# A change to a kernel

A Trainium2 kernel in raw Bass. Each change is traced through the code before it is run; then its result is given, and at the end why.

## The inputs

From the reference program:

~~~python
kernel_name = 'mk_conv_seq_d4_conv_nchw512_r2_53d69e'
~~~

The reference program's inputs, by name, type and shape:

~~~text
x: float32 [8, 256, 32, 32]
L0_conv_concepts: float32 [128, 32]
L0_conv_w_theta: float32 [32, 256]
L0_conv_w_phi: float32 [32, 256]
L0_conv_w_g: float32 [32, 256]
L0_conv_w_o: float32 [256, 32]
L0_conv_gamma_sa: float32 []
L0_conv_gamma_moca: float32 []
L1_conv_conv_w: float32 [10, 256]
L1_conv_conv_b: float32 [10]
L1_conv_lin1_w: float32 [40, 10]
L1_conv_lin2_w: float32 [10, 40]
L1_conv_gamma: float32 [1]
L2_conv_gn_scale: float32 [256]
L2_conv_gn_bias: float32 [256]
L2_conv_w_qkv: float32 [768, 256]
L2_conv_b_qkv: float32 [768]
L2_conv_w_proj: float32 [256, 256]
L2_conv_b_proj: float32 [256]
L3_conv_norm_w: float32 [256]
L3_conv_norm_b: float32 [256]
L3_conv_qkv_w: float32 [768, 256]
L3_conv_qkv_b: float32 [768]
L3_conv_proj_w: float32 [256, 256]
L3_conv_proj_b: float32 [256]
~~~

## The kernel

This version passes the check below. Parts that the changes do not touch are left out, as marked.

~~~python
from contextlib import ExitStack
import concourse.bass as bass
from concourse import mybir
B, C, N, P = 8, 256, 1024, 128
CT = C // P
HALF = 512
MT = N // P
D = 32
H = P // D
K = 10
STEPS = 2 * MT
EXPS = H * STEPS
BANKS = 3
POOL_TILES = (0, 1, 2, 4, 5)
POOL_SUMS = len(POOL_TILES) - 1
FIRST_SUMMED = 3
INVERT_AT = 2
SPREAD_AT = 5
NHEAD = C // D
EPS = 1e-5
QK_COLS = CT * 2 * 2 * P
V_COLS = CT * C
P_COLS = CT * C
W3_COLS = CT * 3 * C
PAIRS = 8
TOK = 8
QUARTER = N // 4
UNITS = 8
FRONT_UNITS = ((), (0, 1), (2,), (3,), (4,), (5,), (6, 7), ())
class Tally:
    def __init__(self, banks=BANKS):
        self.base, self.k, self.banks, self.first = 0, 0, banks, 0
    def add(self, n=1):
        self.k += n
        return self.base + self.k
    def now(self):
        return self.base + self.k
    def slot(self):
        return self.first + (self.k - 1) % self.banks
    def restart(self, banks, first=0):
        self.base, self.k, self.banks, self.first = self.base + self.k, 0, banks, first
    def enter(self, turn, per):
        self.start, self.per = self.base + self.k, per
        self.base, self.k = self.start + turn * per, 0
    def leave(self, turns):
        assert self.k == self.per
        self.base, self.k = self.start + turns * self.per, 0
def wait(eng, sem, value):
    if isinstance(value, int) and value <= 0:
        return
    eng.wait_ge(sem, value)
def wait_apart(eng, sem, value, passed):
    if isinstance(value, int) and value <= 0:
        return
    eng.wait_ge(sem, value)
    if not isinstance(value, int):
        eng.sem_inc(passed, 1)
DVE_SHARE = {"v": 7, "post": 6, "stats": 25, "gn": 6, "qk": 15, "max": 6, "spread": 6}
# ... lines 59 to 88 left out
AFTER = [("reread", 0), ("add", 0, 0), ("encode", 0), ("concepts", 0), ("add", 0, 1), ("softmax", 0),
# ... lines 90 to 92 left out
START = []
# ... lines 94 to 96 left out
def after_jobs():
    jobs = [[] for _ in range(STEPS)]
    jobs[2].append(("spread", -1))
    jobs[MT + SPREAD_AT].append(("spread", 0))
    for n, stage in enumerate(AFTER[:-H]):
        jobs[3 + n // 2].append(stage)
    return jobs
def first_jobs():
    maxima = [("max", h, t, half) for h in range(H) for t in range(MT) for half in range(2)]
    jobs = {("concepts", 1): [("stats",)], ("softmax", 1): [("gn", 0)], ("turn", 1): [("gn", 1)],
            ("add", 1, 0): [("qk", n // 2, n % 2, 0) for n in range(4)],
            ("add", 1, 1): [("v", 0), ("v", 1)]}
    for stage, n in ((("classes",), 4), (("norms",), 6), (("pool",), 2), (("hidden",), 3), (("gates",), 4),
                     (("regate",), 2), (("write", 0), 6), (("write", 1), 6), (("write", 2), 6),
                     (("write", 3), 6)):
        jobs[stage] = maxima[:n]
        maxima = maxima[n:]
    return jobs, maxima + [("qk", n // 2, n % 2, 1) for n in range(4)]
def program(nc, x, w_l0, w_o, concepts, concepts_t, gammas, conv_w, conv_wt, conv_b, lin1_t, lin2_t,
            qk_pack, v_pack, p_pack, w3_pack, b3_row, p3_pack, masks, consts, out):
    f32, f32r, bf16 = mybir.dt.float32, mybir.dt.float32r, mybir.dt.bfloat16
    ALU, ACT, AX = mybir.AluOpType, mybir.ActivationFunctionType, mybir.AxisListType
# ... lines 119 to 121 left out
    with ctx:
        def sb(name, shape, dt=f32):
            return ctx.enter_context(nc.sbuf_tensor(name, shape, dt))
        def sem(name):
            return ctx.enter_context(nc.semaphore(name))
        X = sb("X", [P, B, CT, N])
        QS = [sb(f"QS{i}", [3 * D + 2, H, N], f32r) for i in range(2)]
        KS = [sb(f"KS{i}", [3 * D + 2, H, N], f32r) for i in range(2)]
        HI = sb("HI", [P, 2, N], f32r)
        LO = sb("LO", [P, 2, N], f32r)
        VT = [sb(f"VT{i}", [P, MT, P]) for i in range(2)]
        PR = sb("PR", [P, 4, 2 * HALF])
        ACC = sb("ACC", [P, 2, 2 * HALF])
        OHU = [sb(f"OHU{i}", [P, 2, HALF]) for i in range(2)]
        OH = [[OHU[i][:, h, :] for h in range(2)] for i in range(2)]
        RC = sb("RC", [P, HALF])
        R16 = sb("R16", [P, HALF // D])
        MX = sb("MX", [P, H, MT, 2])
        NM = sb("NM", [P, H, MT])
        NMH = sb("NMH", [P, H, MT], f32r)
        NML = sb("NML", [P, H, MT], f32r)
        ONES = sb("ONES", [P, P])
        XIN, XRES, XN = X[:, 0], X[:, 1], X[:, 2]
        WREG = X[:, 3].rearrange("p t n -> p (t n)")
        WREG2 = X[:, 4].rearrange("p t n -> p (t n)")
        WREG3 = X[:, 6].rearrange("p t n -> p (t n)")
        WQK_ALL = WREG[:, 0:QK_COLS + 8]
        WQK = WQK_ALL[:, 0:QK_COLS].rearrange("p (t u w c) -> p t u w c", t=CT, u=2, w=2)
        BQK = WQK_ALL[:, QK_COLS:QK_COLS + 4].rearrange("p (u w) -> p u w", u=2)
        GNS = WQK_ALL[:, QK_COLS + 4:QK_COLS + 6]
        GNB = WQK_ALL[:, QK_COLS + 6:QK_COLS + 8]
        V_AT = QK_COLS + P
        WV_ALL = WREG[:, V_AT:V_AT + V_COLS + C]
        WV = WV_ALL[:, 0:V_COLS].rearrange("p (t c) -> p t c", t=CT)
        BV = WV_ALL[:, V_COLS:V_COLS + C]
        WP_ALL = WREG2[:, 0:P_COLS + CT]
        WP = WP_ALL[:, 0:P_COLS].rearrange("p (t c) -> p t c", t=CT)
        BP = WP_ALL[:, P_COLS:P_COLS + CT]
# ... lines 160 to 167 left out
        TWO = slice(3 * D, 3 * D + 2)
        B3 = WREG2[TWO, P_COLS + 8:P_COLS + 8 + C]
        MASKS = WREG2[0:TOK, P_COLS + 8 + C:P_COLS + 8 + C + P + 64]
        DEEP = [PR[:, n, :] for n in range(4)] + [X[:, b, n, :] for b in (5, 7) for n in range(2)]
        def exps(i, s, pair):
            return DEEP[(2 * s + pair) % (4 if i is None else 8)]
        QD = [X[:, 3].rearrange("p t n -> p (t n)").rearrange("p (n h) -> p n h", h=NHEAD),
              X[:, 5].rearrange("p t n -> p (t n)").rearrange("p (n h) -> p n h", h=NHEAD)]
        KD = [HI.rearrange("p a n -> p (a n)").bitcast(f32).rearrange("p (g n) -> p g n", g=NHEAD),
              X[:, 7].rearrange("p t n -> p (t n)").rearrange("p (g n) -> p g n", g=NHEAD)]
        LOV = LO.rearrange("p a n -> p (a n)").bitcast(f32).rearrange("p (i c) -> p i c", c=C)
        VTV = [VT[n].rearrange("p m c -> p (m c)").rearrange("p (i c) -> p i c", c=C) for n in range(2)]
        VC = [[LOV[:, i, :] for i in range(MT)], [VTV[i // 4][:, i % 4, :] for i in range(MT)]]
        PV = [PR[:, 2 * n:2 * n + 2, :].rearrange("p a q -> p (a q)") for n in range(2)]
        M3 = sb("M3", [P, PAIRS * 4])
        R3 = sb("R3", [P, 2, PAIRS * 4])
        OT = ACC[:, :, :]
        MA = sb("MA", [TOK, P], bf16)
        MB = sb("MB", [TOK, HALF], bf16)
        ONE2 = KS[0][:, 0, 0:P]
        BZ = KS[0][:, 0, P:P + C]
        BN6 = sb("BN6", [P, CT, 2, 6])
        MV = sb("MV", [P, CT, 2])
        MG = sb("MG", [P, CT])
        DEV = sb("DEV", [P, CT])
        S2 = sb("S2", [P, CT])
        VE = sb("VE", [P, CT])
        RSTD = sb("RSTD", [P, CT])
        GA = sb("GA", [P, CT])
        GT = sb("GT", [P, CT])
        GB = sb("GB", [P, CT])
        MHALF = sb("MHALF", [P, CT])
        CST = sb("CST", [P, 4 * P + H])
        IDENT, GROUP, BLOCK, BMASK = (CST[:, 0:P], CST[:, P:2 * P], CST[:, 2 * P:3 * P], CST[:, 3 * P:3 * P + H])
        SPREAD = CST[:, 3 * P + H:4 * P + H]
        WL0 = sb("WL0", [P, CT, 3 * D])
        WO = sb("WO", [P, H, C])
        CON = sb("CON", [P, D])
        CONT = sb("CONT", [P, H, P])
        GAM = sb("GAM", [P, 3])
        CW = sb("CW", [P, C])
        CW3 = sb("CW3", [P, C])
        CWT = sb("CWT", [P, CT, D])
        CB = sb("CB", [P, 1])
        L1T = sb("L1T", [P, 4 * K])
        L2T = sb("L2T", [4 * K, D])
        ZB = sb("ZB", [P, P])
        RW = sb("RW", [P, 1])
        RWS = sb("RWS", [P, 1])
        WORK = [(HI.rearrange("p a n -> p (a n)").bitcast(f32), LO.rearrange("p a n -> p (a n)").bitcast(f32)),
                (PR[:, 0:2, :].rearrange("p a n -> p (a n)"), PR[:, 2:4, :].rearrange("p a n -> p (a n)"))]
        LATC = [OHU[g].rearrange("p h q -> p (h q)") for g in range(2)]
        LAT = [VT[g].rearrange("p t c -> p (t c)") for g in range(2)]
        ENC = sb("ENC", [P, HALF])
        E = [WORK[g][0].rearrange("p (j q) -> p j q", q=P) for g in range(2)]
        PT = [WORK[g][1].rearrange("p (j q) -> p j q", q=HALF) for g in range(2)]
        OM = [WORK[g][0][:, 0:N] for g in range(2)]
        SQ = [WORK[g][0][:, N:2 * N] for g in range(2)]
        NRM = [WORK[g][1][:, 0:N] for g in range(2)]
        NRI = [WORK[g][1][:, N:2 * N] for g in range(2)]
        PRB = LAT
        CW4 = [LATC[g].rearrange("p (j c) -> p j c", j=H) for g in range(2)]
        CM4 = sb("CM4", [P, 4, H])
        CS = sb("CS", [P, 4 * H])
        CR = sb("CR", [P, 4 * H])
        POOLED = sb("POOLED", [P, 1])
        PM = sb("PM", [P, H])
        HID = sb("HID", [4 * K, H])
        ZE = sb("ZE", [P, 1])
        RG = sb("RG", [P, 1])
        S4 = ctx.enter_context(nc.psum_tensor("S4", [P, 4, HALF], f32))
        RB = ctx.enter_context(nc.psum_tensor("RB", [P, 2, HALF], f32))
        AV = ctx.enter_context(nc.psum_tensor("AV", [P, HALF], f32))
        SUM = ctx.enter_context(nc.psum_tensor("SUM", [P, HALF], f32))
        ST = S4[:, 0:BANKS, :]
        RING = [S4[:, BANKS, :], RB[:, 0, :], RB[:, 1, :]]
        FRONT = RB[:, 0, :]
        CP = [SUM[:, C * n:C * n + C].rearrange("p (r j g) -> p r j g", r=PAIRS, j=4) for n in range(2)]
        O3 = [ENC[:, C * n:C * n + C] for n in range(2)]
        B3N = CW3[TWO, :]
        SC = [WO[:, n, :].rearrange("p (r j g) -> p r j g", r=PAIRS, j=4) for n in range(2)]
        PTK = WO[:, 2:4, :].rearrange("p s (h j g) -> p s h j g", h=NHEAD, j=4)
        x_in = [sem(f"x_in{b}") for b in range(2)]
        w_first = sem("w_first")
        cst_in = sem("cst_in")
        w_in = sem("w_in")
        zeroed = sem("zeroed")
        scaled = sem("scaled")
# ... lines 256 to 296 left out
        v_full3 = sem("v_full3")
        v_kept3 = sem("v_kept3")
        s_full3 = sem("s_full3")
        s_used3 = sem("s_used3")
        s_ready3 = sem("s_ready3")
        e_done3 = sem("e_done3")
        p_ready3 = sem("p_ready3")
        p_in3 = sem("p_in3")
        pv_pool3 = sem("pv_pool3")
        o_ready3 = sem("o_ready3")
        tr_done3 = sem("tr_done3")
        ot_done3 = sem("ot_done3")
        block = ctx.enter_context(nc.Block())
        def iteration(i, window, tallies, turns=None):
            u = 2 * i + 2
            last = isinstance(i, int) and i == B - 1
            first = isinstance(i, int) and i == 0
            window(u, 0, window_jobs(post=not first, prep=not last, gn=not last), i)
            window(u + 1, 1, window_jobs(prep=not last, nxt=not last, gn=last), i)
        RING_PER = 2 + 2 + 4 + 2 + 4 + 64 + 2 + 2 + 4 + 64
        TURNS = B - 2
        TILES = MT * B
        P_DMAS = 2 * PAIRS
        def tokens(n):
            i = n % MT
            first = QUARTER * (i % 4) + P * (i // 4)
            return slice(first, first + P)
        def super_tile(ap, st):
            return ap.rearrange("p (j u) -> p j u", u=QUARTER)[:, :, P * st:P * st + P]
        def front_bank(b, unit):
            return S4[:, unit % 4, :] if b == 0 else FRONT
        def quarters(ap):
            return ap.rearrange("p (j u) -> p j u", u=P)
        @block.sync
        def _(sp):
            def load(dst, src, s):
                sp.dma_start(dst, src).then_inc(s, 16)
            def stacks(u, par):
                wait_apart(sp, stage_ready, u + 1, passed)
                wait(sp, st_full, EXPS * (u - 1))
                for h in range(H):
                    rows = slice(D * h, D * h + D)
                    for j, (q, k) in enumerate(((HI, HI), (LO, HI), (HI, LO))):
                        load(QS[par][D * j:D * j + D, h, :].bitcast(f32), q[rows, 0, :].bitcast(f32), stk[h])
                        load(KS[par][D * j:D * j + D, h, :].bitcast(f32), k[rows, 1, :].bitcast(f32), stk[h])
            def rows(u, par):
                for h in range(H):
                    wait(sp, negmax_ready, H * u + h + 1)
                    for r, src in ((3 * D, NMH), (3 * D + 1, NML)):
                        load(QS[par][r:r + 1, h, :].rearrange("o (p t) -> o p t", t=MT).bitcast(f32),
                             src[:, h, :].bitcast(f32), rows_in[h])
# ... lines 348 to 352 left out
            load(CON[:, :], concepts, w_in)
            sp.wait_ge(zeroed, 1)
            load(CWT[:, :, 0:K], conv_wt.rearrange("(t p) o -> p t o", p=P), w_in)
            load(L2T[:, 0:K], lin2_t, w_in)
# ... lines 357 to 368 left out
            for g in range(2):
                sp.wait_ge(x_final, g + 1)
                for b in range(H * g, H * g + H):
                    load(out_d[b], X[:, b], x_out)
                if g == 0:
                    sp.wait_ge(x_out, 16 * H)
                    load(XIN, out_d[0], xin_in)
                    load(WQK_ALL, qk_pack, wqk_in)
# ... lines 377 to 379 left out
            def sp_iteration(i):
                u = 2 * i + 2
                first, last = isinstance(i, int) and i == 0, isinstance(i, int) and i == B - 1
                wait_apart(sp, xn_ready, CT * (i + 1), passed)
                load(XIN, out_d[(i + 1) % B] if isinstance(i, int) else out_d[bass.ds(i + 1, 1)][0], xin_in)
                stacks(u + 1, 1)
                if first:
                    sp.wait_ge(x_out, 16 * B)
                    load(WP_ALL, p_pack, wp_in)
                    load(P3_ALL, p3_pack, w3_in)
# ... lines 390 to 392 left out
                if not first:
                    wait_apart(sp, y_ready, i, passed)
                    load(out_d[i - 1] if isinstance(i, int) else out_d[bass.ds(i - 1, 1)][0], XRES, y_out)
                rows(u + 1, 1)
                if not last:
                    stacks(u + 2, 0)
                wait_apart(sp, y_out, 16 * i, passed)
                load(XRES, out_d[i] if isinstance(i, int) else out_d[bass.ds(i, 1)][0], xres_in)
                if not last:
                    rows(u + 2, 0)
            sp_iteration(0)
            with sp.Fori(1, B - 1) as i:
                sp_iteration(i)
            sp_iteration(B - 1)
            sp.wait_ge(y_ready, B)
            load(out_d[B - 1], XRES, y_out)
            sp.wait_ge(y_out, 16 * B)
            load(XRES, out_d[0], xres_in)
            def next_xin(b):
                sp.wait_ge(xn_ready, CT * (B + b))
                load(XIN, out_d[b], xin_in)
            def share(b, st):
                S = 2 * b + st
                sp.wait_ge(p_ready3, S + 1)
                if b > 0:
                    sp.wait_ge(pv_pool3, MT * (b - 1) + 4 * st + 4)
                for g in range(PAIRS):
                    cg, pair = g // PAIRS, g % PAIRS
                    load(PTK[TOK * g:TOK * g + TOK, st].rearrange("t h j g -> t (h j g)"),
                         SC[st][64 * cg:64 * cg + 64, pair].rearrange("p j g -> p (j g)"), p_in3)
            def store(b):
                sp.wait_ge(y_ready, B + b + 1)
                load(out_d[b], XRES, y_out)
                if b < B - 1:
                    sp.wait_ge(y_out, 16 * (B + b + 1))
                    load(XRES, out_d[b + 1], xres_in)
            next_xin(1)
# ... lines 430 to 436 left out
            store(B - 1)
            sp.wait_ge(y_out, 16 * 2 * B)
        @block.tensor
        def _(pe):
# ... lines 441 to 443 left out
            def bank():
                wait(pe, ring_free, ring.add() - ring.banks)
                return RING[ring.slot()]
            def all_read():
                wait(pe, ring_free, ring.now())
            def qk_l0(g, which, half):
                dst = bank()
                for t in range(CT):
                    for j in range(H):
                        last = mm(dst[D * j:D * j + D, :], WL0[:, t, D * which:D * which + D],
                                  X[:, H * g + j, t, HALF * half:HALF * half + HALF],
                                  start=(t == 0), stop=(t == CT - 1))
                last.then_inc(ring_full, 1)
            def v_l0(g, part):
                qk_l0(g, 2, part)
                all_read()
                dst = bank()
                for m in range(4):
                    last = nc.tensor.transpose(dst[:, P * m:P * m + P], ENC[:, P * m:P * m + P], IDENT)
                last.then_inc(ring_full, 1)
            def max_scores(u, par, h, t, half):
                if t == 0 and half == 0:
                    wait(pe, stk[h], 96 * (u + 1))
                mm(bank(), QS[par][0:3 * D, h, t:N:MT], KS[par][0:3 * D, h, HALF * half:HALF * half + HALF],
                   start=True, stop=True).then_inc(ring_full, 1)
            def scores(u, par, s, heads):
                half, mt = s // MT, s % MT
                for h in heads:
                    if s == 0:
                        wait(pe, rows_in[h], 2 * 16 * (u + 1))
                    if s == 0 and h == 0:
                        wait(pe, exp_done, EXPS * u)
                    else:
                        wait(pe, exp_done, EXPS * u + H * s + h + 1 - BANKS)
                    mm(ST[:, (H * s + h) % BANKS, :], KS[par][:, h, P * mt:P * mt + P],
                       QS[par][:, h, HALF * half:HALF * half + HALF],
                       start=True, stop=True).then_inc(st_full, 1)
            def values(u, par, s, i):
                half, mt = s // MT, s % MT
                if mt == 0:
                    wait(pe, half_kept, 2 * (2 * u + half))
                    wait(pe, v_ready, 2 * (u + 1))
                wait(pe, exp_done, EXPS * u + H * s + H)
                for h in range(H):
                    last = mm(AV[D * h:D * h + D, :], VT[par][:, mt, D * h:D * h + D],
                              exps(i, s, h // 2)[:, HALF * (h % 2):HALF * (h % 2) + HALF],
                              start=(mt == 0), stop=(mt == MT - 1))
                if mt in POOL_TILES:
                    last.then_inc(av_done, 1)
# ... lines 493 to 506 left out
            def v_product(u, part, batch, unit):
                dst = bank()
                if part == 0:
                    pe.wait_ge(wv_in, 16)
                for m in range(4):
                    mt = 4 * part + m
                    for t in range(CT):
                        last = mm(dst[:, P * m:P * m + P], XN[:, t, P * mt:P * mt + P],
                                  WV[:, t, P * unit:P * unit + P], start=(t == 0), stop=(t == CT - 1))
                last.then_inc(ring_full, 1)
            def qk_product(which, half, batch, unit):
                dst = bank()
                if which == 0 and half == 0:
                    pe.wait_ge(wqk_in, 16)
                    wait(pe, xn_ready, CT * (batch + 1))
                for t in range(CT):
                    last = mm(dst, WQK[:, t, unit, which, :], XN[:, t, HALF * half:HALF * half + HALF],
                              start=(t == 0), stop=(t == CT - 1))
                last.then_inc(ring_full, 1)
            def group_sums(k, batch):
                dst = bank()
                wait(pe, gn_ready, 2 * batch + k + 1)
                mm(dst[:, 0:CT], GROUP, MV[:, :, 0] if k == 0 else S2[:, :],
                   start=True, stop=True).then_inc(ring_full, 1)
            def output_product(o, half, batch):
                dst = bank()
                if o == 0 and half == 0:
                    pe.wait_ge(wp_in, 16)
                    wait(pe, norm_done, 2 * (2 * batch + 4))
                for t in range(CT):
                    last = mm(dst, WP[:, t, P * o:P * o + P], OH[t][half],
                              start=(t == 0), stop=(t == CT - 1))
                last.then_inc(ring_full, 1)
            def spread(n):
                wait(pe, inverse_in, 16 * (n + 1))
                mm(bank(), SPREAD, RC[:, :], start=True, stop=True).then_inc(ring_full, 1)
# ... lines 543 to 645 left out
            def prepare(jobs):
                for job in jobs:
                    if job[0] == "gn":
                        group_sums(job[1], 0)
                    elif job[0] == "qk":
                        qk_product(job[1], job[2], 0, job[3])
                    elif job[0] == "v":
                        v_product(2, job[1], 0, 0)
                    elif job[0] == "max":
                        max_scores(2, 0, *job[1:])
# ... lines 656 to 692 left out
            def front_qk(b, unit):
# ... lines 694 to 696 left out
                dst = front_bank(b, unit)
                wait(pe, qk_kept3, 2 * (UNITS * b + unit - (3 if b == 0 else 0)))
                for h in (2 * pair, 2 * pair + 1):
                    for t in range(CT):
# ... lines 701 to 706 left out
            def front_v(b, i):
                n = MT * b + i
                wait(pe, v_kept3, n - (n % 2 if b == 0 else 0))
                wait(pe, ot_done3, n - MT - 4)
                if i == 0:
                    pe.wait_ge(xn_ready, CT * (B + b + 1))
                dst = AV[:, C * (n % 2):C * (n % 2) + C]
                for t in range(CT):
                    mm(dst, XN[:, t, tokens(n)], W3[:, t, 2 * C:3 * C], start=(t == 0), stop=False)
                mm(dst, ONE2, BZ, start=False, stop=True).then_inc(v_full3, 1)
# ... lines 717 to 731 left out
            def transpose3(n):
                pe.wait_ge(o_ready3, n + 1)
                wait(pe, ot_done3, n)
                pe.wait_ge(v_kept3, min(TILES, n + MT + 5))
                for t in range(CT):
                    last = nc.tensor.transpose(AV[:, P * t:P * t + P],
                                               O3[n % 2][:, P * t:P * t + P], IDENT)
                last.then_inc(tr_done3, 1)
            def project3(b, st, o):
                pe.wait_ge(ot_done3, MT * b + 4 * st + 4)
                dst = bank()
                for t in range(CT):
                    last = mm(quarters(dst), WP3[:, t, P * o:P * o + P], super_tile(OT[:, t, :], st),
                              start=(t == 0), stop=(t == CT - 1))
                last.then_inc(ring_full, 1)
# ... lines 747 to 785 left out
        def _(act):
            cs = Tally()
            def keep_half(u, par, half):
                wait(act, half_done, 2 * u + half + 1)
                wait(act, norm_done, 2 * u + half)
                nc.scalar.activation(RC[:, :], SUM[:, :], ACT.Copy).then_inc(half_kept, 1)
                nc.scalar.activation(OH[par][half], AV[:, :], ACT.Copy).then_inc(half_kept, 1)
                wait(act, half_kept, 2 * (2 * u + half) + 1)
                act.dma_start(R16[:, :],
                              RC[0:P:D, :].rearrange("h (p c) -> h p c", p=D)).then_inc(sums_in, 16)
            def return_inverse(n):
                wait(act, inverted, n + 1)
                act.dma_start(RC[0:P:D, :].rearrange("h (p c) -> h p c", p=D),
                              R16[:, :]).then_inc(inverse_in, 16)
            def window(u, par, jobs, i, trail=True):
                for s in range(STEPS):
                    for h in range(H):
                        pair, one = h // 2, h % 2
                        wait(act, st_full, EXPS * u + H * s + h + 1)
                        if one == 0:
                            prior = s - (2 if i is None else 4)
                            wait(act, av_done, STEPS * u + prior + 1)
                            if prior % MT in POOL_TILES:
                                wait(act, pool_used, 2 * POOL_SUMS * (2 * u + prior // MT)
                                     + 2 * max(POOL_TILES.index(prior % MT) - 1, 0) + pair + 1)
                        nc.scalar.activation(exps(i, s, pair)[:, HALF * one:HALF * one + HALF],
# ... lines 812 to 825 left out
            def after(g, stage):
                if stage[0] == "concepts":
                    act.wait_ge(cs_ready, cs.add())
                    nc.scalar.activation(E[g], E[g], ACT.Exp).then_inc(act_done, 1)
                elif stage[0] == "norms":
                    act.wait_ge(cs_ready, cs.add())
                    nc.scalar.activation(NRM[g], NRM[g], ACT.Sqrt).then_inc(act_done, 1)
                elif stage[0] == "gates":
                    act.wait_ge(cs_ready, cs.add())
                    nc.scalar.activation(ZE[:, :], ZE[:, :], ACT.Sigmoid).then_inc(act_done, 1)
            def apply3(batch):
                wait(act, pool_gn, 4 * (batch + 1))
                for t in range(CT):
                    nc.scalar.activation(XN[:, t], XIN[:, t], ACT.Identity, bias=GB[:, t:t + 1],
                                         scale=GA[:, t:t + 1]).then_inc(xn_ready, 1)
            act.wait_ge(cs_ready, cs.add())
            nc.scalar.activation(RWS[:, :], RW[:, :], ACT.Sqrt).then_inc(act_done, 1)
            window(0, 0, None, None, trail=False)
# ... lines 844 to 854 left out
            def keep_qk(b, unit):
                which, pair = unit // 4, unit % 4
                act.wait_ge(qk_full3, UNITS * b + unit + 1)
                for h in (2 * pair, 2 * pair + 1):
                    src = front_bank(b, unit)[:, QUARTER * (h % 2):QUARTER * (h % 2) + QUARTER]
                    dst = QD[b % 2][:, :, h] if which == 0 else KD[b % 2][:, h, :]
                    nc.scalar.activation(dst, src, ACT.Identity,
                                         bias=BQK3[:, NHEAD * which + h:NHEAD * which + h + 1]
                                         ).then_inc(qk_kept3, 1)
            def keep_v(b, i):
                n = MT * b + i
                act.wait_ge(v_full3, n + 1 + (1 - n % 2 if b == 0 else 0))
                wait(act, pv_pool3, n - 2 * MT + 1)
                nc.scalar.activation(VC[b % 2][i], AV[:, C * (n % 2):C * (n % 2) + C],
                                     ACT.Copy).then_inc(v_kept3, 1)
            def exp3(b, st):
                act.wait_ge(s_ready3, 2 * b + st + 1)
                nc.scalar.activation(CP[st], CP[st], ACT.Exp,
                                     scale=float(D) ** -0.5).then_inc(e_done3, 1)
            def share(b, st):
                act.wait_ge(p_ready3, 2 * b + st + 1)
                if b > 0:
                    act.wait_ge(pv_pool3, MT * (b - 1) + 4 * st + 4)
                for g in range(PAIRS, 2 * PAIRS):
                    pair = g - PAIRS
                    act.dma_start(PTK[TOK * g:TOK * g + TOK, st].rearrange("t h j g -> t (h j g)"),
                                  SC[st][64:P, pair].rearrange("p j g -> p (j g)")).then_inc(p_in3, 16)
            def keep_o(n):
                act.wait_ge(tr_done3, n + 1)
                nc.scalar.activation(OT[:, :, tokens(n)],
                                     AV[:, 0:C].rearrange("p (t q) -> p t q", t=CT),
                                     ACT.Copy).then_inc(ot_done3, 1)
            keep_half(2 * B + 1, 1, 1)
            for unit in range(4):
                keep_qk(0, unit)
            return_inverse(2 * (2 * B + 1) + 1)
            for unit in range(4, UNITS):
                keep_qk(0, unit)
            for i in range(MT):
                keep_v(0, i)
                if i == 3:
                    exp3(0, 0)
            apply3(B + 1)
            for b in range(B + 1):
                for k in range(MT):
                    n = MT * b + k - 5
                    if b < B and k in (0, 5):
                        share(b, k // 4)
                    if b < B and k == 4:
                        exp3(b, 1)
                    if 0 <= n < TILES:
                        keep_o(n)
                    if b < B - 1:
                        for unit in FRONT_UNITS[k]:
                            keep_qk(b + 1, unit)
                        keep_v(b + 1, k)
                if b < B - 2:
                    apply3(B + b + 2)
                if b < B - 1:
                    exp3(b + 1, 0)
        @block.gpsimd
        def _(pool):
            gn = Tally()
            def norm_factors(batch, scale, bias):
                wait(pool, var_ready, batch + 1)
                def link(ins):
                    ins.then_inc(pool_gn, 1)
                    wait_apart(pool, pool_gn, gn.add(), passed)
                link(nc.gpsimd.tensor_tensor(RSTD[:, :], VE[:, :], MHALF[:, :], ALU.pow))
                link(nc.gpsimd.tensor_tensor(GA[:, :], RSTD[:, :], scale, ALU.mult))
                link(nc.gpsimd.tensor_tensor(GT[:, :], MG[:, :], GA[:, :], ALU.mult))
                link(nc.gpsimd.tensor_tensor(GB[:, :], bias, GT[:, :], ALU.subtract))
            def norm_apply(batch):
                pool.wait_ge(wqk_in, 16)
                norm_factors(batch, GNS, GNB)
                for t in range(CT):
                    nc.gpsimd.tensor_scalar(XN[:, t], XIN[:, t], GA[:, t:t + 1], GB[:, t:t + 1],
                                            ALU.mult, ALU.add).then_inc(xn_ready, 1)
            def window(u, par, jobs, i):
                for s in range(STEPS):
# ... lines 935 to 962 left out
                iteration(i, window, None)
                gn.leave(TURNS)
            iteration(B - 1, window, None)
            def products(n):
                b, i = n // MT, n % MT
                st, j = i // 4, i % 4
                pool.wait_ge(p_in3, 16 * P_DMAS * (2 * b + st + 1))
                pool.wait_ge(v_kept3, n + 1)
                wait(pool, o_ready3, n - 1)
                grid = [P, NHEAD, D, NHEAD]
                nc.gpsimd.tensor_tensor(
                    PV[n % 2].rearrange("p (h d g) -> p h d g", h=NHEAD, d=D),
                    PTK[:, st, :, j, :].unsqueeze(2).broadcast_to(grid),
                    VC[b % 2][i].rearrange("p (g d) -> p d g", d=D).unsqueeze(1).broadcast_to(grid),
                    ALU.mult).then_inc(pv_pool3, 1)
            norm_factors(B + 1, GNS3, GNB3)
            for b in range(B + 1):
                for k in range(MT):
                    n = MT * b + k - 3
                    if b < B - 2 and k == 5:
                        norm_factors(B + b + 2, GNS3, GNB3)
                    if 0 <= n < TILES:
                        products(n)
        @block.vector
        def _(dve):
# ... lines 988 to 990 left out
            def link(ins, alone=False):
                ins.then_inc(dve_step, 1)
                if alone:
                    wait_apart(dve, dve_step, steps.add(), passed)
                else:
                    dve.wait_ge(dve_step, steps.add())
            def bank():
                wait(dve, ring_full, ring.add())
                return RING[ring.slot()]
            def own():
                dve.wait_ge(ring_free, ring.now())
# ... lines 1002 to 1014 left out
            def keep_v(u, par, part, bias):
                src = bank()
                wait(dve, half_done, 2 * (u - 1))
                nc.vector.tensor_tensor(VT[par][:, 4 * part:4 * part + 4, :],
                                        src.rearrange("p (m c) -> p m c", c=P),
                                        bias.unsqueeze(1).broadcast_to([P, 4, P]),
                                        ALU.add).then_inc(ring_free, 1)
                own()
                dve.sem_inc(v_ready, 1)
            def keep_v_l0(u, part):
                nc.vector.tensor_copy(ENC[:, :], bank()).then_inc(ring_free, 1)
                keep_v(u, u, part, ZB[:, :])
            def row_max(u, par, h, t, half):
                nc.vector.tensor_reduce(out=MX[:, h, t, half:half + 1], in_=bank(), op=ALU.max,
                                        axis=AX.X).then_inc(ring_free, 1)
                if t == MT - 1 and half == 1:
                    own()
                    wait(dve, rows_in[h], 2 * 16 * u)
                    link(nc.vector.tensor_reduce(out=NM[:, h, :], in_=MX[:, h], op=ALU.max, axis=AX.X,
                                                 negate=True))
                    link(nc.vector.tensor_copy(NMH[:, h, :], NM[:, h, :]))
                    nc.vector.tensor_tensor(NML[:, h, :], NM[:, h, :], NMH[:, h, :].bitcast(f32),
                                            ALU.subtract).then_inc(negmax_ready, 1)
            def invert(n):
                wait(dve, half_kept, 2 * (n + 1))
                wait(dve, sums_in, 16 * (n + 1))
                nc.vector.reciprocal(R16[:, :], R16[:, :]).then_inc(inverted, 1)
            def normalise(par, half):
                nc.vector.tensor_tensor(OH[par][half], OH[par][half], bank(), ALU.mult).then_inc(ring_free, 1)
                own()
                dve.sem_inc(norm_done, 1)
            def statistics(batch):
                wait(dve, xin_in, 16 * (batch + 1))
                for t in range(CT):
                    for half in range(2):
                        last = nc.vector.bn_stats(BN6[:, t, half, :], XIN[:, t, HALF * half:HALF * half + HALF])
                link(last, alone=True)
                link(nc.vector.bn_aggr(MV[:, 0, :], BN6[:, 0]), alone=True)
                link(nc.vector.bn_aggr(MV[:, 1, :], BN6[:, 1]))
                dve.sem_inc(gn_ready, 1)
            def group_stats(k, batch):
                src = bank()
                if k == 0:
                    nc.vector.tensor_copy(MG[:, :], src[:, 0:CT]).then_inc(ring_free, 1)
                    own()
                    link(nc.vector.tensor_tensor(DEV[:, :], MV[:, :, 0], MG[:, :], ALU.subtract))
                    link(nc.vector.tensor_tensor(S2[:, :], DEV[:, :], DEV[:, :], ALU.mult))
                    link(nc.vector.tensor_tensor(S2[:, :], S2[:, :], MV[:, :, 1], ALU.add))
                    dve.sem_inc(gn_ready, 1)
                else:
                    nc.vector.tensor_scalar(VE[:, :], src[:, 0:CT], EPS, None, ALU.add).then_inc(ring_free, 1)
                    own()
                    dve.sem_inc(var_ready, 1)
            def residual(o, half, batch, bias):
                src = bank()
                cols = slice(HALF * half, HALF * half + HALF)
                if o == 0 and half == 0:
                    wait(dve, xres_in, 16 * (batch + 1))
                nc.vector.scalar_tensor_tensor(out=XRES[:, o, cols], in0=src, scalar=bias[:, o:o + 1],
                                               in1=XRES[:, o, cols], op0=ALU.add,
                                               op1=ALU.add).then_inc(ring_free, 1)
                if o == CT - 1 and half == 1:
                    own()
                    dve.sem_inc(y_ready, 1)
# ... lines 1079 to 1106 left out
            def reread(dst, src):
                link(nc.vector.transpose(dst.rearrange("p (a c) -> p a c", c=D),
                                         src.rearrange("p (l a) -> p a l", a=D)))
                dve.sem_inc(pe_ready, 1)
            def after(g, stage):
# ... lines 1112 to 1117 left out
                elif what == "add":
                    for j in range(H):
                        for t in range(CT):
                            xs = X[:, H * g + j, t, HALF * half:HALF * half + HALF]
                            nc.vector.scalar_tensor_tensor(out=xs, in0=bank(),
                                                           scalar=GAM[:, stage[1]:stage[1] + 1], in1=xs,
                                                           op0=ALU.mult, op1=ALU.add).then_inc(ring_free, 1)
                elif what == "encode":
                    nc.vector.tensor_copy(ENC[:, :], bank()).then_inc(ring_free, 1)
# ... lines 1127 to 1289 left out
            def step(ins):
                ins.then_inc(dve_step, 1)
                return steps.add()
            def centre(b, st):
                S, rows = 2 * b + st, CP[st].rearrange("p r j g -> p (r j) g")
                dve.wait_ge(s_full3, S + 1)
                scored = nc.vector.tensor_reduce(
                    out=CP[st].rearrange("p r j g -> p j r g"),
                    in_=S4[:, :, :].rearrange("p j (r g t) -> p j r g t", r=PAIRS, g=NHEAD),
                    op=ALU.max, axis=AX.X)
                scored.then_inc(s_used3, 1)
                dve.wait_ge(s_used3, S + 1)
                link(nc.vector.tensor_reduce(out=M3[:, :], in_=rows, op=ALU.max, axis=AX.X))
                nc.vector.tensor_tensor(rows, rows, M3[:, :].unsqueeze(2).broadcast_to([P, 4 * PAIRS, NHEAD]),
                                        ALU.subtract).then_inc(s_ready3, 1)
            def weigh(b, st):
                S, rows = 2 * b + st, CP[st].rearrange("p r j g -> p (r j) g")
                dve.wait_ge(e_done3, S + 1)
                wait(dve, p_in3, 16 * P_DMAS * (S - 1))
                link(nc.vector.tensor_reduce(out=R3[:, 0, :], in_=rows, op=ALU.add, axis=AX.X))
                link(nc.vector.reciprocal(R3[:, 1, :], R3[:, 0, :]))
                nc.vector.tensor_tensor(SC[st].rearrange("p r j g -> p (r j) g"), rows,
                                        R3[:, 1, :].unsqueeze(2).broadcast_to([P, 4 * PAIRS, NHEAD]),
                                        ALU.mult).then_inc(p_ready3, 1)
            def outputs(n):
                dve.wait_ge(pv_pool3, n + 1)
                wait(dve, tr_done3, n - 1)
                nc.vector.tensor_reduce(out=O3[n % 2], in_=PV[n % 2].rearrange("p (c g) -> p c g", g=NHEAD),
                                        op=ALU.add, axis=AX.X).then_inc(o_ready3, 1)
            def residual3(b, st, o):
                src = bank()
                if st == 0 and o == 0:
                    dve.wait_ge(xres_in, 16 * (B + b + 1))
                cols = super_tile(XRES[:, o, :], st)
                nc.vector.scalar_tensor_tensor(out=cols, in0=quarters(src), scalar=BP3[:, o:o + 1], in1=cols,
                                               op0=ALU.add, op1=ALU.add).then_inc(ring_free, 1)
                if st == 1 and o == CT - 1:
                    own()
                    dve.sem_inc(y_ready, 1)
            statistics(B + 1)
            centre(0, 0)
            group_stats(0, B + 1)
            group_stats(1, B + 1)
            weigh(0, 0)
            for b in range(B + 1):
                for k in range(MT):
                    n = MT * b + k - 4
                    if b > 0 and k in (2, 3, 6, 7):
                        residual3(b - 1, k // 4, 0 if k in (2, 6) else 1)
                    if b < B - 2 and k in (5, 6):
                        group_stats(k - 5, B + b + 2)
                    if b < B and k == 4:
                        centre(b, 1)
                    if 0 <= n < TILES:
                        outputs(n)
                    if b < B and k == 4:
                        weigh(b, 1)
                    if 0 < b < B and k == 0:
                        weigh(b, 0)
                    if b < B - 2 and k == 2:
                        statistics(B + b + 2)
                if b < B - 1:
                    centre(b + 1, 0)
def kernel(**inputs):
    import numpy as np
    import concourse.bacc as bacc
    from concourse.bass_utils import run_bass_kernel_spmd
    a = {k: np.asarray(v) for k, v in inputs.items()}
    def column(v):
        return v.reshape(CT, P).T
    def rows(w):
        return w.T.reshape(CT, P, C).transpose(1, 0, 2)
    def heads(v):
        return np.tile(v.reshape(NHEAD, D).T, (4, 1))
    def packs(wq, wk, wv, wp, bq, bk, bv, bp, scale, bias):
        qk = np.stack([rows(wq).reshape(P, CT, 2, P), rows(wk).reshape(P, CT, 2, P)], axis=3)
        bqk = np.stack([column(bq), column(bk)], axis=2)
        return (np.concatenate([qk.reshape(P, -1), bqk.reshape(P, -1), column(scale), column(bias)], axis=1),
                np.concatenate([rows(wv).reshape(P, -1), np.broadcast_to(bv[None], (P, C))], axis=1),
                np.concatenate([rows(wp).reshape(P, -1), column(bp)], axis=1))
    w2 = a["L2_conv_w_qkv"].reshape(C // D, 3, D, C)
# ... lines 1371 to 1379 left out
    arrays = {
# ... lines 1381 to 1400 left out
        "masks": np.concatenate([np.tile(np.repeat(np.eye(TOK), NHEAD, axis=1), (1, 2)),
                                 np.tile(-2.0 ** 100 * (1 - np.eye(TOK)), (1, NHEAD))],
# ... lines 1403 to 1407 left out
    for name, v in arrays.items():
        v = np.ascontiguousarray(v)
        fed[f"in_{name}"] = v
        args.append(nc.dram_tensor(f"in_{name}", v.shape, mybir.dt.from_np(v.dtype), kind="ExternalInput").ap())
    args.append(nc.dram_tensor("out_y", (B, C, N), mybir.dt.float32, kind="ExternalOutput").ap())
# ... lines 1413 to 1416 left out
~~~

## The check

Each version is built for the chip and then run in the instruction-level simulator with its race detector on. The run must end, and the outputs must be finite and agree with the reference within bounds. A version can fail by a data race, a semaphore race, a deadlock, NaN or inf, wrong values, a read of memory that it has not written, or a refusal by the build. The simulator fills memory that was never written with NaN and refuses most reads of bytes that still belong to an earlier tile.

## Change 1, to the kernel above

~~~diff
--- before.py
+++ after.py
@@ -26,6 +26,7 @@
 TOK = 8
 QUARTER = N // 4
 UNITS = 8
+POOL_HEADS = 7
 FRONT_UNITS = ((), (0, 1), (2,), (3,), (4,), (5,), (6, 7), ())
 class Tally:
     def __init__(self, banks=BANKS):
@@ -243,6 +244,8 @@
         RING = [S4[:, BANKS, :], RB[:, 0, :], RB[:, 1, :]]
         FRONT = RB[:, 0, :]
         CP = [SUM[:, C * n:C * n + C].rearrange("p (r j g) -> p r j g", r=PAIRS, j=4) for n in range(2)]
+        CPV = [SUM[:, C * n:C * n + (NHEAD - POOL_HEADS) * 4 * NHEAD].rearrange("p (h j g) -> p h j g", j=4, g=NHEAD)
+               for n in range(2)]
         O3 = [ENC[:, C * n:C * n + C] for n in range(2)]
         B3N = CW3[TWO, :]
         SC = [WO[:, n, :].rearrange("p (r j g) -> p r j g", r=PAIRS, j=4) for n in range(2)]
@@ -303,6 +306,8 @@
         p_ready3 = sem("p_ready3")
         p_in3 = sem("p_in3")
         pv_pool3 = sem("pv_pool3")
+        pv_dve3 = sem("pv_dve3")
+        p_kept3 = sem("p_kept3")
         o_ready3 = sem("o_ready3")
         tr_done3 = sem("tr_done3")
         ot_done3 = sem("ot_done3")
@@ -416,6 +421,7 @@
                 sp.wait_ge(p_ready3, S + 1)
                 if b > 0:
                     sp.wait_ge(pv_pool3, MT * (b - 1) + 4 * st + 4)
+                    sp.wait_ge(p_kept3, 2 * (b - 1) + st + 1)
                 for g in range(PAIRS):
                     cg, pair = g // PAIRS, g % PAIRS
                     load(PTK[TOK * g:TOK * g + TOK, st].rearrange("t h j g -> t (h j g)"),
@@ -865,6 +871,7 @@
                 n = MT * b + i
                 act.wait_ge(v_full3, n + 1 + (1 - n % 2 if b == 0 else 0))
                 wait(act, pv_pool3, n - 2 * MT + 1)
+                wait(act, pv_dve3, n - 2 * MT + 1)
                 nc.scalar.activation(VC[b % 2][i], AV[:, C * (n % 2):C * (n % 2) + C],
                                      ACT.Copy).then_inc(v_kept3, 1)
             def exp3(b, st):
@@ -875,10 +882,15 @@
                 act.wait_ge(p_ready3, 2 * b + st + 1)
                 if b > 0:
                     act.wait_ge(pv_pool3, MT * (b - 1) + 4 * st + 4)
+                    act.wait_ge(p_kept3, 2 * (b - 1) + st + 1)
                 for g in range(PAIRS, 2 * PAIRS):
                     pair = g - PAIRS
                     act.dma_start(PTK[TOK * g:TOK * g + TOK, st].rearrange("t h j g -> t (h j g)"),
                                   SC[st][64:P, pair].rearrange("p j g -> p (j g)")).then_inc(p_in3, 16)
+            def keep_p(b, st):
+                act.wait_ge(p_in3, 16 * P_DMAS * (2 * b + st + 1))
+                wait(act, pv_dve3, MT * b + 4 * st)
+                nc.scalar.activation(CPV[st], PTK[:, st, POOL_HEADS:NHEAD], ACT.Copy).then_inc(p_kept3, 1)
             def keep_o(n):
                 act.wait_ge(tr_done3, n + 1)
                 nc.scalar.activation(OT[:, :, tokens(n)],
@@ -902,6 +914,8 @@
                         share(b, k // 4)
                     if b < B and k == 4:
                         exp3(b, 1)
+                    if b < B and k in (3, 7):
+                        keep_p(b, k // 4)
                     if 0 <= n < TILES:
                         keep_o(n)
                     if b < B - 1:
@@ -969,10 +983,11 @@
                 pool.wait_ge(p_in3, 16 * P_DMAS * (2 * b + st + 1))
                 pool.wait_ge(v_kept3, n + 1)
                 wait(pool, o_ready3, n - 1)
-                grid = [P, NHEAD, D, NHEAD]
+                heads = slice(0, POOL_HEADS)
+                grid = [P, POOL_HEADS, D, NHEAD]
                 nc.gpsimd.tensor_tensor(
-                    PV[n % 2].rearrange("p (h d g) -> p h d g", h=NHEAD, d=D),
-                    PTK[:, st, :, j, :].unsqueeze(2).broadcast_to(grid),
+                    PV[n % 2].rearrange("p (h d g) -> p h d g", h=NHEAD, d=D)[:, heads],
+                    PTK[:, st, heads, j, :].unsqueeze(2).broadcast_to(grid),
                     VC[b % 2][i].rearrange("p (g d) -> p d g", d=D).unsqueeze(1).broadcast_to(grid),
                     ALU.mult).then_inc(pv_pool3, 1)
             norm_factors(B + 1, GNS3, GNB3)
@@ -1311,7 +1326,21 @@
                 nc.vector.tensor_tensor(SC[st].rearrange("p r j g -> p (r j) g"), rows,
                                         R3[:, 1, :].unsqueeze(2).broadcast_to([P, 4 * PAIRS, NHEAD]),
                                         ALU.mult).then_inc(p_ready3, 1)
+            def products(n):
+                b, i = n // MT, n % MT
+                st, j = i // 4, i % 4
+                dve.wait_ge(p_kept3, 2 * b + st + 1)
+                dve.wait_ge(v_kept3, n + 1)
+                wait(dve, o_ready3, n - 1)
+                heads = slice(POOL_HEADS, NHEAD)
+                grid = [P, NHEAD - POOL_HEADS, D, NHEAD]
+                nc.vector.tensor_tensor(
+                    PV[n % 2].rearrange("p (h d g) -> p h d g", h=NHEAD, d=D)[:, heads],
+                    CPV[st][:, :, j, :].unsqueeze(2).broadcast_to(grid),
+                    VC[b % 2][i].rearrange("p (g d) -> p d g", d=D).unsqueeze(1).broadcast_to(grid),
+                    ALU.mult).then_inc(pv_dve3, 1)
             def outputs(n):
+                dve.wait_ge(pv_dve3, n + 1)
                 dve.wait_ge(pv_pool3, n + 1)
                 wait(dve, tr_done3, n - 1)
                 nc.vector.tensor_reduce(out=O3[n % 2], in_=PV[n % 2].rearrange("p (c g) -> p c g", g=NHEAD),
@@ -1341,6 +1370,7 @@
                     if b < B and k == 4:
                         centre(b, 1)
                     if 0 <= n < TILES:
+                        products(n)
                         outputs(n)
                     if b < B and k == 4:
                         weigh(b, 1)
~~~

### Trace

1. The diff, hunk by hunk.
 - `POOL_HEADS = 7`: one of the 8 heads leaves GPSIMD.
 - `CPV[n]`: `SUM` columns 256n to 256n+31, viewed [P, 1, 4, 8]. It aliases the start of `CP[n]` in PSUM.
 - Semaphores `pv_dve3`, `p_kept3`.
 - Both `share` functions gain a wait on `p_kept3`.
 - ACT `keep_v` gains a wait on `pv_dve3`.
 - ACT `keep_p` copies `PTK[:, st, 7:8]` to `CPV[st]`, called at k = 3 and 7.
 - GPSIMD `products` covers heads 0 to 6 of `PV[n % 2]`.
 - DVE `products` covers head 7, reading `CPV[st]` and `VC`.
 - `outputs` waits on `pv_dve3`. The DVE loop calls `products(n)` before `outputs(n)`.

2. Shapes and legality. `CPV` spans 1*4*8 = 32 fp32 columns and the rearrange gives h = 1. The copy source is [P, 1, 4, 8], the same shape. DVE `products` takes one PSUM input, one SBUF input and an SBUF output of [P, 1, 32, 8]. The Trainium skill's PSUM page allows one PSUM tensor input on VectorE, and the fp32 ACT write is legal. GPSIMD touches only SBUF. No storage is added.

3. Is every byte of `PV` written? Heads 0 to 6 fill columns 0 to 1791 and head 7 fills 1792 to 2047. `outputs` waits for both counts at n+1. Both writers wait `o_ready3 >= n-1`, so tile n-2 has been reduced before its slot is reused. This closes.

4. Can `PTK` be overwritten before `keep_p` reads it? `share(b, st)` waits `p_kept3 >= 2*(b-1)+st+1`. For (1,0) that is 1, set by `keep_p(0,0)`; for (1,1) it is 2, set at k = 7 of b = 0. The reader itself waits `p_in3 >= 256*(2b+st+1)`. The total covers all DMAs of that and earlier shares, and the next share waits for a `weigh` that DVE issues after a `products` waiting for this `keep_p`, so partial fills do not satisfy it early. Closed by these lines.

5. Can `VC` be overwritten? `keep_v(2, 0)`, n = 16, waits `pv_dve3 >= 1`, so tile 0 is done on DVE. n = 63 waits for 48, which covers tile 47. The new line closes it.

6. Can the bytes of `CPV[st]` be lost? `keep_p(b,0)` follows `p_in3`, which follows `weigh(b,0)`, so the old `CP[0]` is consumed. DVE reads `CPV[0]` for tiles 8b to 8b+3 at k = 4 to 7 and then issues `centre(b+1, 0)`. The last read has completed, because `outputs` waited on its `pv_dve3`. `CPV[1]` is read for tiles 8b+4 to 8b+7 at k = 0 to 3 of b+1, before `centre(b+1,1)` at k = 4. By bytes this is sound.

7. Does a new wait close a cycle? `keep_p(b,0)` waits `pv_dve3 >= 8b`: tile 8b-1, DVE k = 3 of the same b. The preceding `outputs(8b-2)` needs `tr_done3 >= 8b-3`, hence `transpose3(8b-4)`, which asks `v_kept3 >= 8b+9`, supplied by ACT at k = 0. `keep_p(b,1)` at k = 7 needs tile 8b+3. Its predecessor `outputs(8b+2)` needs `transpose3(8b)`, with `v_kept3 >= 8b+13` from k = 4 and `ot_done3 >= 8b` from `keep_o(8b-1)` at k = 4. Both come earlier on ACT. At b = 8 only tiles 60 to 63 remain, with `p_kept3` at 16. No cycle appears in the printed lines; the order on PE is partly left out.

8. Is each semaphore fed in one order? `p_kept3` has one incrementer, ACT, and `pv_dve3` has one, DVE. All waits name absolute counts. No ambiguity.

9. Is the bank shared safely, as well as the bytes? `SUM` is [P, 512] fp32, exactly one 2 KiB bank, and both `CP` and both `CPV` lie in it on all four quadrants. The Trainium skill's PSUM page says ScalarE and VectorE accesses to one bank and quadrant at once raise `PSUM_COLLISION`, reads against reads and disjoint columns included.
 In the earlier kernel the SUM users in this phase alternate: `centre` signals `s_ready3`, ACT runs `exp3`, and `weigh` waits `e_done3`. Between them DVE runs only `outputs`, which reads `PV` in SBUF.
 Now DVE at k = 4, b = 0 issues `centre(0,1)`, `products(0)`, `outputs(0)`, `weigh(0,1)`. The last instruction of `centre` raises `s_ready3` to 2, and ACT starts `exp3(0,1)`, reading and writing SUM columns 256 to 511. `products(0)` waits `p_kept3 >= 1`, `v_kept3 >= 1` and nothing for `o_ready3`. `keep_p(0,0)` is at ACT k = 3, ahead of `exp3(0,1)` at k = 4, so `p_kept3` does not wait for the exponent. `v_kept3` was reached in the prologue. Thus DVE reads SUM columns 0 to 7 with no order against `exp3(0,1)`. The first wait on `e_done3` for it is in `weigh(0,1)`, two calls later.

10. Does ACT wait for that product instead? `exp3` waits only `s_ready3 >= 2b+st+1`. `s_ready3` comes from the subtract before `products`. No `pv_dve3` wait stands between `keep_p(0,0)` and `exp3(0,1)`: `keep_v(1,3)` has value 11-16+1 = -4, which is skipped. The pair is unordered both ways.

11. Other pairs on that bank. `centre(0,1)` waits `s_full3 >= 2`, not `p_kept3 >= 1`, so its writes to SUM can meet the ACT write of `keep_p(0,0)`; the left-out `scores3` placement could order this pair. `keep_p(b,0)` waits for DVE tiles up to 8b-1, which orders it after the old `CPV[1]` reads. At b = 1, k = 0, `products(4)` reads `CPV[1]` after `centre(1,0)` has released `exp3(1,0)`. It waits `p_kept3 >= 2` from k = 7, before that `exp3`, and again not `e_done3`. The same hole recurs each batch: a middle trip, b = 3, has `products(24)` beside `exp3(3,1)`.

12. Weighing. Bytes, counts, shapes and slot reuse hold, and no deadlock or wrong value is seen first. The bank is the weak place. `products(0)` against `exp3(0,1)` is a DVE read beside an ACT read and write in bank SUM with no semaphore between them, certain to be unordered from the printed lines. `centre` against `keep_p` is a possible second. The forecast is a race report for a PSUM bank conflict.

Verdict before the run: it fails with a data race (chance of passing: 12 in 100).

### Result

The version failed with a data race.

~~~text
PsumBankConflict: PSUM bank conflict (core 0): DVE WRITE(SUM) and the earlier Activation WRITE(SUM) both use PSUM bank 7, partitions 0-31, and nothing orders them: the earlier instruction is Activation instruction #1352 and engine DVE is only synchronized with Activation instructions through #1348.
Prior Instruction I-10438 : ACT Activation wait:S[p_in3]>=256 out=[dt.float32@SUM_set:[[512, 128], [1, 32]]] in=[dt.float32@WO_set+736:[[1024, 128], [1, 32]], 0, 1, 0] func=ActivationFunctionType.Copy  update:S[p_kept3]++1
Current Instruction I-14878 : DVE TensorReduce wait:S[s_full3]>=2 out=[dt.float32@SUM_set+256:[[512, 128], [8, 4], [32, 8], [1, 8]]] in=[dt.float32@S4_set:[[2048, 128], [8, 256], [1, 8]]] op=AluOpType.max axis=AxisListType.X  update:S[s_used3]++1
~~~

## Trying a fix

Step 11 named this pair: `keep_p(0, 0)`, Activation #1352, writes `SUM` while the reduce of `centre(0, 1)` waits only `s_full3` >= 2. Step 9 found `products` beside `exp3`. `centre` must wait for `p_kept3`, `products` for the released `exp3`; both waits keep the copy in PSUM.

~~~diff
--- before.py
+++ after.py
@@ -1309,4 +1309,5 @@
                 S, rows = 2 * b + st, CP[st].rearrange("p r j g -> p (r j) g")
                 dve.wait_ge(s_full3, S + 1)
+                wait(dve, p_kept3, S)
                 scored = nc.vector.tensor_reduce(
                     out=CP[st].rearrange("p r j g -> p j r g"),
@@ -1331,4 +1332,5 @@
                 st, j = i // 4, i % 4
                 dve.wait_ge(p_kept3, 2 * b + st + 1)
+                dve.wait_ge(e_done3, min(2 * B, 2 * b + st + 2))
                 dve.wait_ge(v_kept3, n + 1)
                 wait(dve, o_ready3, n - 1)
~~~

`centre` now follows the preceding `keep_p`, and each `products` follows the `exp3` released before it; `min` caps the last tiles at the 16 exponents that exist. `keep_p` already waits for the older products through `pv_dve3`. The new risk is a cycle: `centre(b + 1, 0)` now needs `keep_p(b, 1)` at ACT k = 7. The printed waits close none, but the PE order is partly left out, so a deadlock remains the main doubt. Chance of passing: 87 in 100.

The patched version passed the check.

The pass confirms that the `p_kept3` wait orders the reported pair and that the two waits leave no deadlock, the main doubt, which rested on left-out PE lines. It does not show that the `e_done3` wait was needed, since neither wait ran alone. The patch cures the fault and gives up overlap: the first `products` after a `centre`, and the `outputs` behind it, now follow the exponent. The patched version was not run on a chip.

## Why change 1 failed

The deciding rule is the Trainium skill's PSUM page: two engines in one bank and quadrant at once raise `PSUM_COLLISION`, disjoint columns included, and a colliding ScalarE or VectorE write is mostly dropped, unless it collides only with a read. Before the change, `s_ready3` and `e_done3` handed the bank from `centre` to `exp3` and on to `weigh`, so no ACT access met a DVE one. A chip is harmed whenever the two overlap in time (not run).

The trace in hindsight. The forecast was right, and step 9 decided it by asking about the bank after step 6 had cleared the bytes. Step 11 named the reported pair.

Step 12 ranks `centre` against `keep_p` as only "a possible second". The message names that pair, and DVE issues `centre(0, 1)` before `products(0)`. Step 9 is false in "Between them DVE runs only `outputs`": the prologue runs `group_stats(0, B + 1)` and `group_stats(1, B + 1)` between `centre(0, 0)` and `weigh(0, 0)`; neither touches `SUM`.

The doubt in step 11 rested on left-out `scores3`; the result settles that nothing there orders the pair. The trace's own pair, `products(0)` beside `exp3(0, 1)`, was not run to a report; the patched version orders it by the wait on `e_done3`.

To carry over. When a change puts a new buffer into spare or reused columns of a PSUM bank, check each new access against every access that another of TensorE, ScalarE and VectorE makes to that bank on the same 32-partition quadrants. Each such pair needs an order, one way or the other. Start with the first access issued after the new write, and do not stop at the readers of the new bytes.
